# Store of the layer-1 normalised features to DRAM in the prepare stage: which engine issues it, from which buffer, and the semaphores around it

A Trainium2 kernel in raw Bass, reviewed for correctness before it was run.

## The reference

~~~python
import numpy as np
import jax
import jax.numpy as jnp
def _softmax(x, axis=-1):
    return jax.nn.softmax(x, axis=axis)
def _gelu(x):
    return jax.nn.gelu(x, approximate=True)
def _silu(x):
    return jax.nn.silu(x)
def _sigmoid(x):
    return jax.nn.sigmoid(x)
def _layernorm(x, axis=-1, eps=1e-05):
    m = jnp.mean(x, axis=axis, keepdims=True)
    v = jnp.var(x, axis=axis, keepdims=True)
    return (x - m) / jnp.sqrt(v + eps)
def _scatter_add(tgt, idx, src, axis=0):
    return tgt.at[idx].add(src)
def _segment_sum(src, seg, n):
    return jax.ops.segment_sum(src, seg, n)
kernel_name = 'mk_gnn_preln_d2_gnn_r8_29ce80'
def setup_inputs(seed: int=0):
    np.random.seed(seed)
    _w = jnp.asarray
    def _rec_inputs():
        import jax
        import jax.numpy as jnp
        _gk = jax.random.key(seed)
        x = -0.0009044 + 1 * jax.random.normal(jax.random.fold_in(_gk, 1), (12500, 32), jnp.float32)
        _s = jax.random.randint(jax.random.fold_in(_gk, 2), (200000,), 0, 12500, jnp.int32)
        _d = jax.random.randint(jax.random.fold_in(_gk, 3), (200000,), 0, 12500, jnp.int32)
        _loop = jnp.arange(12500, dtype=jnp.int32)
        src = jnp.concatenate([_s, _d, _loop])
        dst = jnp.concatenate([_d, _s, _loop])
        _o = jnp.argsort(dst, stable=True)
        src = src[_o]
        dst = dst[_o]
        edge_attr_2 = -5.09086e-05 + 0.577461 * jax.random.normal(jax.random.fold_in(_gk, 12), (412500, 2), jnp.float32)
        edge_type_16 = jax.random.randint(jax.random.fold_in(_gk, 14), (412500,), 0, 16, jnp.int32)
        edge_weight1 = jax.random.uniform(jax.random.fold_in(_gk, 15), (412500, 1), jnp.float32, 0.0, 1)
        return (x, src, dst, edge_attr_2, edge_type_16, edge_weight1)
    x, src, dst, edge_attr_2, edge_type_16, edge_weight1 = _rec_inputs()
    def _L0_gnn_setup():
        import jax, jax.numpy as jnp
        import numpy as np
        N_NODES = 6250
        N_EDGES = 200000
        F_IN = 32
        F_OUT = 32
        BASIS = (4, 4)
        def _tent_basis(u, n):
            centers = jnp.linspace(-1.0, 1.0, n, dtype=u.dtype)
            h = 2.0 / (n - 1)
            return jnp.maximum(0.0, 1.0 - jnp.abs(u[:, None] - centers[None, :]) / h)
        key = jax.random.key(seed)
        k1, k2, k3, k4, k5 = jax.random.split(key, 5)
        x = jax.random.normal(k1, (N_NODES, F_IN), dtype=jnp.float32)
        edge_attr = jax.random.uniform(k2, (N_EDGES, 2), dtype=jnp.float32, minval=-1.0, maxval=1.0)
        weight = jax.random.uniform(k3, (*BASIS, F_IN, F_OUT), dtype=jnp.float32, minval=-0.05, maxval=0.05)
        src = jax.random.randint(k4, (N_EDGES,), 0, N_NODES)
        tgt = jax.random.randint(k5, (N_EDGES,), 0, N_NODES)
        edge_index = jnp.stack([tgt, src], axis=0).astype(jnp.int64)
        return {'x': x, 'edge_attr': edge_attr, 'weight': weight, 'edge_index': edge_index}
    _L0_gnn_all = _L0_gnn_setup()
    _L0_gnn_in = {k: v for k, v in _L0_gnn_all.items() if k in ('weight',)}
    del _L0_gnn_all
    def _L1_gnn_setup():
        import jax, jax.numpy as jnp
        import numpy as np
        N = 12500
        E = 200000
        IN = 32
        OUT = 32
        R = 16
        B = 8
        key = jax.random.key(seed)
        k = jax.random.split(key, 7)
        inputs = jax.random.normal(k[0], (N, IN), jnp.float32)
        weight = jax.random.normal(k[1], (B, IN, OUT), jnp.float32) * (1.414 * (2.0 / (IN + OUT)) ** 0.5)
        w_comp = jax.random.normal(k[2], (R, B), jnp.float32) * (1.414 * (2.0 / (R + B)) ** 0.5)
        norm = jax.random.uniform(k[3], (E, 1), jnp.float32)
        src = jax.random.randint(k[4], (E,), 0, N)
        dst = jax.random.randint(k[5], (E,), 0, N)
        rel_type = jax.random.randint(k[6], (E,), 0, R)
        return {'inputs': inputs, 'weight': weight, 'w_comp': w_comp, 'norm': norm, 'src': src, 'dst': dst, 'rel_type': rel_type}
    _L1_gnn_all = _L1_gnn_setup()
    _L1_gnn_in = {k: v for k, v in _L1_gnn_all.items() if k in ('weight', 'w_comp')}
    del _L1_gnn_all
    return {'x': x, 'src': src, 'dst': dst, 'edge_attr_2': edge_attr_2, 'edge_type_16': edge_type_16, 'edge_weight1': edge_weight1, 'L0_gnn_weight': _L0_gnn_in['weight'], 'L1_gnn_weight': _L1_gnn_in['weight'], 'L1_gnn_w_comp': _L1_gnn_in['w_comp']}
def reference(x, src, dst, edge_attr_2, edge_type_16, edge_weight1, L0_gnn_weight, L1_gnn_weight, L1_gnn_w_comp):
    import jax
    import jax.numpy as jnp
    def _L0_gnn_ref(x, edge_attr, weight, edge_index):
        import jax, jax.numpy as jnp
        import numpy as np
        N_NODES = 6250
        N_EDGES = 200000
        F_IN = 32
        F_OUT = 32
        BASIS = (4, 4)
        def _tent_basis(u, n):
            centers = jnp.linspace(-1.0, 1.0, n, dtype=u.dtype)
            h = 2.0 / (n - 1)
            return jnp.maximum(0.0, 1.0 - jnp.abs(u[:, None] - centers[None, :]) / h)
        k1, k2, f_in, f_out = weight.shape
        n_nodes = x.shape[0]
        bu = _tent_basis(edge_attr[:, 0], k1)
        bv = _tent_basis(edge_attr[:, 1], k2)
        basis = (bu[:, :, None] * bv[:, None, :]).reshape(-1, k1 * k2)
        xj = x[edge_index[1]]
        w2 = weight.reshape(k1 * k2, f_in, f_out)
        msg = basis[:, 0:1] * (xj @ w2[0])
        for k in range(1, k1 * k2):
            msg = msg + basis[:, k:k + 1] * (xj @ w2[k])
        out = jax.ops.segment_sum(msg, edge_index[0], num_segments=n_nodes)
        return out
    def _L1_gnn_ref(inputs, weight, w_comp, norm, src, dst, rel_type):
        import jax, jax.numpy as jnp
        import numpy as np
        N = 12500
        E = 200000
        IN = 32
        OUT = 32
        R = 16
        B = 8
        n, in_feat = inputs.shape
        num_bases, _, out_feat = weight.shape
        w = jnp.matmul(w_comp, weight.reshape(in_feat, num_bases, out_feat))
        w = w.reshape(-1, in_feat, out_feat)
        h_rel = jnp.einsum('ni,rio->nro', inputs, w)
        msg = h_rel[src, rel_type] * norm
        h = jax.ops.segment_sum(msg, dst, num_segments=n)
        return h
    edge_index = jnp.stack([src, dst])
    h = jnp.maximum(_layernorm(x, axis=-1), 0.0)
    x = x + _L0_gnn_ref(h, edge_attr_2, L0_gnn_weight, edge_index)
    h = jnp.maximum(_layernorm(x, axis=-1), 0.0)
    x = x + _L1_gnn_ref(h, L1_gnn_weight, L1_gnn_w_comp, edge_weight1, src, dst, edge_type_16)
    return x
_drawn_inputs = setup_inputs
def setup_inputs(seed=0):
    import zlib
    import numpy as np
    out = dict(_drawn_inputs(seed))
    spreads = {}
    factors = {}
    for name, (base, spread) in spreads.items():
        noise = np.random.default_rng([zlib.crc32(name.encode()), seed]).standard_normal(out[name].shape)
        drawn = base * np.exp(spread * noise) if base else spread * noise
        out[name] = jnp.asarray(drawn.astype(out[name].dtype))
    for name, factor in factors.items():
        out[name] = (out[name] * factor).astype(out[name].dtype)
    return out
~~~

## The kernel before

This version passed the check below.

Parts that the change does not touch are left out, as marked.

~~~python
from contextlib import ExitStack
import numpy as np
import concourse.bass as bass
from concourse import mybir
ALU = mybir.AluOpType
ACT = mybir.ActivationFunctionType
AX = mybir.AxisListType.X
F32 = mybir.dt.float32
I32 = mybir.dt.int32
BF16 = mybir.dt.bfloat16
P = 128
FEAT = 32
NODES = 12500
EDGES = 412500
RELS = 16
BASES = 8
GRID = 4
EPS = 1e-5
TILES = -(-NODES // P)
LAST_ROWS = NODES - (TILES - 1) * P
GROUP = 7
GROUPS = TILES // GROUP
GCOLS = GROUP * FEAT
assert GROUPS * GROUP == TILES and GROUPS % 2 == 0
QUARTERS = 4
PER_PART = 4
BLOCK = P * PER_PART
TILES_PER_BLOCK = QUARTERS * PER_PART
BLOCKS = 2 * -(-EDGES // (2 * QUARTERS * BLOCK))
QEDGES = BLOCKS * BLOCK
PADDED = QUARTERS * QEDGES
assert PADDED >= EDGES
REC = 8
R_DST, R_SRC, R_TYPE, R_ATTR, R_NORM = 0, 1, 2, 3, 5
STAGE_CHUNKS = 14
STAGE_COLS = EDGES // P // STAGE_CHUNKS
STAGED = P * STAGE_CHUNKS * STAGE_COLS
TAIL_COLS = (PADDED - STAGED) // P
TAIL_ROWS, TAIL_REST = divmod(EDGES - STAGED, TAIL_COLS)
assert TAIL_COLS * P + STAGED == PADDED and STAGE_CHUNKS == GROUPS
ORDER_PARTS = 125
ORDER_COLS = EDGES // ORDER_PARTS
assert ORDER_COLS * ORDER_PARTS == EDGES
SPAN = 132
PART_SPANS = ORDER_COLS // SPAN
assert PART_SPANS * SPAN == ORDER_COLS
NODE_ROWS = TILES * P
ACC_WORDS = (NODE_ROWS + P) // P * FEAT
ZERO_STORES = 32
ZERO_WORDS = PADDED * FEAT // P // ZERO_STORES
assert ZERO_WORDS * ZERO_STORES * P == PADDED * FEAT and ZERO_WORDS >= ACC_WORDS
COPIES = 8
COPY_SET = 4
ADD_SET = 2
ADD_SETS = COPIES // ADD_SET
ADD_ROUNDS = TILES_PER_BLOCK // COPIES
TAB2_NODE = RELS * FEAT
W_COLS = GRID * GRID * FEAT
W_BANKS = 4
def gnn_kernel(nc, x, src, dst, edge_attr, edge_type, edge_weight, w_basis, w_rel, w_comp, out):
    records = nc.dram_tensor("records", [PADDED + 1, REC], I32)
    h_table = nc.dram_tensor("h_table", [NODE_ROWS, FEAT], F32)
    placed = nc.dram_tensor("placed", [PADDED + NODE_ROWS, FEAT], F32)
    starts = nc.dram_tensor("starts", [QUARTERS, FEAT], F32)
    accs = [nc.dram_tensor(f"acc{n}", [NODE_ROWS + P, FEAT], F32) for n in range(COPIES)]
    table2 = nc.dram_tensor("table2", [TILES * P * RELS, FEAT], F32)
    sums = nc.dram_tensor("sums", [PADDED + 1, FEAT], F32)
    with ExitStack() as ctx:
        def sb(name, shape, dt=F32):
            return ctx.enter_context(nc.sbuf_tensor(name, shape, dt))
        def sem(name):
            return ctx.enter_context(nc.semaphore(name))
# ... lines 73 to 88 left out
        prepare(nc, x, src, dst, edge_attr, edge_type, edge_weight, w_basis, w_rel, w_comp,
                records, sums, accs, x_sb, ident, w1_sb, w2_sb, node_id, last_edge, local_id,
                group_base, eps_sb, spare_row, ident_b, in_order, lower, fours, limits,
                h_table, placed)
        ordered_scatter_loop(nc, in_order, records, h_table, placed, starts, accs, ident, ident_b, w1_sb,
                             spare_row, fours, limits)
        any_order_loop(nc, 1, in_order, records, h_table, accs, ident, w1_sb, spare_row, lower)
        update_nodes(nc, accs, table2, x_sb, ident, w2_sb, eps_sb)
        ordered_edge_loop(nc, in_order, records, table2, sums, ident, ident_b)
# ... lines 98 to 105 left out
LN_STEPS = 5
def ln_group(nc, dve, ln, xg, j, h, ln_step, var_ready, std_ready, h_ready):
    b = j * LN_STEPS
    dve.sem_inc(ln_step, 1)
    xg3 = xg.rearrange("p (t f) -> p t f", f=FEAT)
    nc.vector.tensor_reduce(ln["total"][:], xg3, AX, ALU.add).then_inc(ln_step, 1)
    dve.wait_ge(ln_step, b + 2)
    nc.vector.scalar_tensor_tensor(
        out=ln["cent"][:], in0=ln["total"][:].unsqueeze(2).to_broadcast([P, GROUP, FEAT]),
        scalar=-1.0 / FEAT, in1=xg3, op0=ALU.mult, op1=ALU.add).then_inc(ln_step, 1)
    dve.wait_ge(ln_step, b + 3)
    nc.vector.tensor_tensor(ln["square"][:], ln["cent"][:], ln["cent"][:], ALU.mult).then_inc(ln_step, 1)
    dve.wait_ge(ln_step, b + 4)
    nc.vector.tensor_reduce(ln["var"][:, h, :], ln["square"][:], AX, ALU.add).then_inc(var_ready, 1)
    dve.wait_ge(std_ready, j + 1)
    nc.vector.reciprocal(ln["rstd"][:], ln["std"][:, h, :]).then_inc(ln_step, 1)
    dve.wait_ge(ln_step, b + 5)
    nc.vector.scalar_tensor_tensor(
        out=ln["h"][:, h, :].rearrange("p (t f) -> p t f", f=FEAT), in0=ln["cent"][:], scalar=0.0,
        in1=ln["rstd"][:].unsqueeze(2).to_broadcast([P, GROUP, FEAT]),
        op0=ALU.max, op1=ALU.mult).then_inc(h_ready, 1)
    dve.wait_ge(h_ready, j + 1)
def turn_and_multiply(nc, pe, ln, ps_t, ps_w, ht, w_sb, ident, j, h, first,
                      h_ready, turned, ht_ready, product, evacuated):
    pe.wait_ge(h_ready, j + 1)
    if not first:
        pe.wait_ge(ht_ready, j - 1)
    nc.tensor.transpose(ps_t[h][:, 0:P], ln["h"][:, h, 0:P], ident[:])
    nc.tensor.transpose(ps_t[h][0:GCOLS - P, P:2 * P], ln["h"][:, h, P:GCOLS], ident[:]).then_inc(turned, 1)
    pe.wait_ge(ht_ready, j + 1)
    for k in range(GROUP):
# ... lines 137 to 139 left out
        nc.tensor.matmul(ps_w[k % W_BANKS][:], ht[rows, h, k // 4, :], w_sb[rows, :],
                         start=True, stop=True).then_inc(product, 1)
def root(nc, act, ln, eps_sb, j, h, var_ready, std_ready):
    act.wait_ge(var_ready, j + 1)
    nc.scalar.activation(ln["std"][:, h, :], ln["var"][:, h, :], ACT.Sqrt, bias=eps_sb[:],
                         scale=1.0 / FEAT).then_inc(std_ready, 1)
def table_rows(nc, act, ln, ps_t, ps_w, ht, rows_sb, eps_sb, table, j, h, first, more,
               var_ready, std_ready, turned, ht_ready, product, evacuated, stored):
    act.wait_ge(turned, j + 1)
# ... lines 149 to 152 left out
    if more:
        root(nc, act, ln, eps_sb, j + 1, 1 - h, var_ready, std_ready)
    words = TAB2_NODE
    for k in range(GROUP):
# ... lines 157 to 163 left out
        act.dma_start(
            bass.AP(table, n * P * words, [[words, P], [1, words]]),
            rows_sb[:, k, 0:words]).then_inc(stored[k], 16)
def prepare(nc, x, src, dst, edge_attr, edge_type, edge_weight, w_basis, w_rel, w_comp,
            records, sums, accs, x_sb, ident, w1_sb, w2_sb, node_id, last_edge, local_id,
            group_base, eps_sb, spare_row, ident_b, in_order, lower, fours, limits,
                h_table, placed):
    with ExitStack() as ctx:
        def sb(name, shape, dt=F32):
            return ctx.enter_context(nc.sbuf_tensor(name, shape, dt))
        def ps(name, shape=(P, 512)):
            return ctx.enter_context(nc.psum_tensor(name, list(shape), F32))
        sems = []
        def sem(name):
            sems.append(nc.alloc_semaphore(name))
            return sems[-1]
        ln = ln_buffers(sb)
        zero_rows = sb("zero_rows", [P, ZERO_WORDS])
        spare_int = sb("spare_int", [P, 1], I32)
# ... lines 183 to 214 left out
        upto = sb("upto", [P, 1 + TILES])
        shift = sb("shift", [P, P])
        wrap = sb("wrap", [P, P])
        has = sb("has", [P, TILES])
        edge = sb("edge", [P, 2, TILES])
        quarter = sb("quarter", [P, 2, TILES])
        row = sb("row", [P, 2, TILES])
        spare = sb("spare", [P, 2, TILES])
        first_row = sb("first_row", [P, TILES], I32)
        h_all = sb("h_all", [P, TILES * FEAT])
        place_row = sb("place_row", [P, 2, GROUP], I32)
        place_h = sb("place_h", [P, 2, GROUP, FEAT])
        dst_all = sb("dst_all", [P, ORDER_COLS + 1], I32)
        falls = sb("falls", [P, ORDER_COLS])
        n_falls = sb("n_falls", [P, 1])
        ones = sb("ones", [P, P])
        ordered = sb("ordered", [P, 1])
        wr_sb = sb("wr_sb", [BASES, 2 * RELS, FEAT])
        wct = sb("wct", [BASES, RELS])
        wct_pad = sb("wct_pad", [BASES, 2, P])
        ps_spans, ps_a, ps_b = ps("ps_spans"), ps("ps_a"), ps("ps_b")
        x_pad, x_in, w_in = sem("x_pad"), sem("x_in"), sem("w_in")
        raw_in = [sem(f"raw_in{i}") for i in range(2)]
        rec_out = [sem(f"rec_out{i}") for i in range(2)]
        rec_zero, rec_made = sem("rec_zero"), sem("rec_made")
        tail_zero, tail_in, tail_made, tail_out = sem("tail_zero"), sem("tail_in"), sem("tail_made"), sem("tail_out")
        const_step, ident_ready = sem("const_step"), sem("ident_ready")
        ln_step, var_ready, std_ready, h_ready = sem("ln_step"), sem("var_ready"), sem("std_ready"), sem("h_ready")
        h_stored = [sem(f"h_stored{h}") for h in range(2)]
        zero_ready, acc_zeroed = sem("zero_ready"), sem("acc_zeroed")
        spans_marked, spans_counted = sem("spans_marked"), sem("spans_counted")
        wrel_ready, setup, search = sem("wrel_ready"), sem("setup"), sem("search")
        idx_ready, span_used = sem("idx_ready"), sem("span_used")
        span_got = [sem(f"span_got{i}") for i in range(2)]
        before_ready = sem("before_ready")
        pool_waited = sem("pool_waited")
        inside_step = sem("inside_step")
        counted = sem("counted")
        order_set, order_in, order_step, order_ready = sem("order_set"), sem("order_in"), sem("order_step"), sem("order_ready")
        h_kept, place_zeroed, place_ready = sem("h_kept"), sem("place_zeroed"), sem("place_ready")
        placed_out = [sem(f"placed_out{h}") for h in range(2)]
        raw = [(raw_dst, dst, 1), (raw_src, src, 1), (raw_type, edge_type, 1),
               (raw_attr, edge_attr, 2), (raw_norm, edge_weight, 1)]
        tail = [(t_dst, dst, 1), (t_src, src, 1), (t_type, edge_type, 1), (t_attr, edge_attr, 2),
                (t_norm, edge_weight, 1)]
        with nc.Block() as block:
            @block.sync
            def _(sp):
                sp.wait_ge(order_set, 1)
                sp.dma_start(dst_all[0:ORDER_PARTS - 1, :],
                             bass.AP(dst.tensor, 0, [[ORDER_COLS, ORDER_PARTS - 1], [1, ORDER_COLS + 1]])
                             ).then_inc(order_in, 16)
                sp.dma_start(dst_all[ORDER_PARTS - 1:ORDER_PARTS, 0:ORDER_COLS],
                             bass.AP(dst.tensor, (ORDER_PARTS - 1) * ORDER_COLS, [[ORDER_COLS, 1], [1, ORDER_COLS]])
                             ).then_inc(order_in, 16)
                whole = (TILES - 1) * P
                sp.wait_ge(x_pad, 1)
                sp.dma_start(x_sb[:, 0:(TILES - 1) * FEAT].rearrange("p (t f) -> p t f", f=FEAT),
                             x[0:whole, :].rearrange("(t p) f -> p t f", p=P)).then_inc(x_in, 16)
                sp.dma_start(x_sb[0:LAST_ROWS, (TILES - 1) * FEAT:], x[whole:NODES, :]).then_inc(x_in, 16)
                for v in range(GRID):
                    sp.dma_start(w1_sb[FEAT * v:FEAT * v + FEAT, :].rearrange("i (u o) -> i u o", o=FEAT),
                                 w_basis[:, v, :, :].rearrange("u i o -> i u o")).then_inc(w_in, 16)
                sp.dma_start(wr_sb[:], bass.AP(w_rel.tensor, 0, [[FEAT, BASES], [BASES * FEAT, 2 * RELS], [1, FEAT]])
                             ).then_inc(w_in, 16)
                with nc.allow_non_contiguous_dma("128 words"):
                    sp.dma_start(wct[:], w_comp.rearrange("r b -> b r")).then_inc(w_in, 16)
                def load(c, h):
                    for tile, array, width in raw:
                        n = width * STAGE_COLS
                        sp.dma_start(tile[:, h, :], bass.AP(array.tensor, c * n, [[n * STAGE_CHUNKS, P], [1, n]])
                                     ).then_inc(raw_in[h], 16)
                def store(c, h):
                    sp.wait_ge(rec_made, c + 1)
                    n = REC * STAGE_COLS
                    sp.dma_start(bass.AP(records, REC + c * n, [[n * STAGE_CHUNKS, P], [1, n]]),
                                 rec[:, h, :, :].rearrange("p e r -> p (e r)")).then_inc(rec_out[h], 16)
                load(0, 0)
                load(1, 1)
                with sp.Fori(0, STAGE_CHUNKS // 2 - 1) as i:
                    for h in range(2):
                        store(2 * i + h, h)
                        load(2 * i + h + 2, h)
                for h in range(2):
                    store(STAGE_CHUNKS - 2 + h, h)
                sp.wait_ge(tail_zero, 5)
                for tile, array, width in tail:
                    n = width * TAIL_COLS
                    sp.dma_start(tile[0:TAIL_ROWS, :], bass.AP(array.tensor, width * STAGED, [[n, TAIL_ROWS], [1, n]])
                                 ).then_inc(tail_in, 16)
                    sp.dma_start(tile[TAIL_ROWS:TAIL_ROWS + 1, 0:width * TAIL_REST],
                                 bass.AP(array.tensor, width * STAGED + TAIL_ROWS * n, [[n, 1], [1, width * TAIL_REST]])
                                 ).then_inc(tail_in, 16)
                sp.wait_ge(tail_made, 8)
                sp.dma_start(bass.AP(records, REC * (STAGED + 1), [[REC * TAIL_COLS, P], [1, REC * TAIL_COLS]]),
                             t_rec[:, :, :].rearrange("p e r -> p (e r)")).then_inc(tail_out, 16)
                sp.dma_start(bass.AP(records, 0, [[REC, 1], [1, REC]]), lead[:]).then_inc(tail_out, 16)
                sp.dma_start(bass.AP(sums, PADDED * FEAT, [[FEAT, 1], [1, FEAT]]), zeros[:]).then_inc(tail_out, 16)
                sp.wait_ge(tail_out, 48)
                for h in range(2):
                    sp.wait_ge(rec_out[h], 16 * (STAGE_CHUNKS // 2))
            @block.gpsimd
            def _(pool):
                nc.gpsimd.memset(ident[:], 0.0).then_inc(const_step, 1)
                nc.gpsimd.memset(shift[:], 0.0).then_inc(const_step, 1)
                nc.gpsimd.memset(wrap[:], 0.0).then_inc(const_step, 1)
                nc.gpsimd.memset(fours[:], 0.0).then_inc(const_step, 1)
                nc.gpsimd.memset(lower[:], 1.0).then_inc(const_step, 1)
                pool.wait_ge(const_step, 5)
                for half in range(2):
                    nc.gpsimd.iota(fours[half * P // 2:(half + 1) * P // 2, half:half + 1].bitcast(I32),
                                   pattern=[[0, 1]], base=(127 + 64) << 23, channel_multiplier=-(2 << 23)
                                   ).then_inc(const_step, 1)
                    pool.wait_ge(const_step, 6 + half)
                nc.gpsimd.affine_select(out=ident[:], in_=ident[:], compare_op=ALU.not_equal, fill=1.0,
                                        base=0, pattern=[[-1, P]], channel_multiplier=1)
                nc.gpsimd.affine_select(out=shift[:], in_=shift[:], compare_op=ALU.not_equal, fill=1.0,
                                        base=1, pattern=[[-1, P]], channel_multiplier=1)
                nc.gpsimd.affine_select(out=wrap[:], in_=wrap[:], compare_op=ALU.not_equal, fill=1.0,
                                        base=1 - P, pattern=[[-1, P]], channel_multiplier=1)
                nc.gpsimd.iota(id_int[:], pattern=[[P, TILES]], base=0, channel_multiplier=1)
                nc.gpsimd.iota(column[:], pattern=[[1, P]], base=0, channel_multiplier=0)
                nc.gpsimd.iota(tile_base[:], pattern=[[P, TILES]], base=0, channel_multiplier=0)
                nc.gpsimd.iota(local_int[:], pattern=[[1, GROUP * P]], base=0, channel_multiplier=0)
                nc.gpsimd.iota(spare_int[:], pattern=[[0, 1]], base=NODE_ROWS, channel_multiplier=1)
                nc.gpsimd.affine_select(out=lower[:], in_=lower[:], compare_op=ALU.is_gt, fill=0.0,
                                        base=0, pattern=[[-1, P]], channel_multiplier=1)
                nc.gpsimd.iota(base_int[:], pattern=[[-GROUP * P, GROUPS]], base=0,
# ... lines 343 to 388 left out
            def _(dve):
# ... lines 390 to 415 left out
                hi = first_hi[0:ORDER_PARTS, :].unsqueeze(2).to_broadcast(wide)
                bases = tile_base[0:ORDER_PARTS, :].unsqueeze(1).to_broadcast(wide)
                nc.vector.tensor_tensor(in_tile[0:ORDER_PARTS, :, :], hi, bases, ALU.is_equal)
                nc.vector.tensor_tensor(in_lower[0:ORDER_PARTS, :, :], hi, bases, ALU.is_lt).then_inc(spans_marked, 1)
                nc.vector.tensor_tensor(falls[0:ORDER_PARTS, :], dst_all[0:ORDER_PARTS, 1:],
                                        dst_all[0:ORDER_PARTS, 0:ORDER_COLS], ALU.is_lt).then_inc(order_step, 1)
                dve.wait_ge(order_step, 1)
                nc.vector.tensor_reduce(n_falls[0:ORDER_PARTS, :], falls[0:ORDER_PARTS, :], AX, ALU.add
                                        ).then_inc(order_step, 1)
                dve.wait_ge(spans_counted, 1)
                nc.vector.tensor_scalar(span_no[:], ps_spans[:, 0:TILES], -1.0, 0.0, ALU.add, ALU.max).then_inc(search, 1)
                dve.wait_ge(search, 1)
                nc.vector.tensor_scalar(span_base[:], span_no[:], float(SPAN), None, ALU.mult).then_inc(search, 1)
                def indices(i, h):
                    nodes = bass.ds((2 * i + h) * GROUP, GROUP)
                    nc.vector.tensor_copy(ids[:, h, :], node_id[:, nodes])
                    nc.vector.tensor_copy(span_idx[:, h, :], span_no[:, nodes]).then_inc(idx_ready, 1)
                indices(0, 0)
                indices(0, 1)
                dve.wait_ge(w_in, 96)
                for par in range(2):
                    last = nc.vector.tensor_copy(
                        wct_pad[:, par, :].rearrange("b (g q r) -> b g q r", g=4, q=2)[:, :, par, :],
                        wct[:].unsqueeze(1).to_broadcast([BASES, 4, RELS]))
                last.then_inc(setup, 1)
                dve.wait_ge(x_in, 32)
                def normalise(j, h, first):
                    if not first:
                        dve.wait_ge(h_stored[h], 16 * (j - h) // 2)
                    ln_group(nc, dve, ln, x_sb[:, bass.ds(j * GCOLS, GCOLS)], j, h, ln_step,
                             var_ready, std_ready, h_ready)
                dve.wait_ge(wrel_ready, 1)
                nc.vector.tensor_copy(w2_sb[:], ps_a[:]).then_inc(setup, 1)
                dve.wait_ge(setup, 8)
                dve.wait_ge(rec_zero, 1)
                def make(i, h, first):
                    dve.wait_ge(raw_in[h], 80 * i + 80)
                    if not first:
                        dve.wait_ge(rec_out[h], 16 * i)
                    r = rec[:, h, :, :]
                    rf = r.bitcast(F32)
                    nc.vector.tensor_copy(r[:, :, R_DST], raw_dst[:, h, :])
                    nc.vector.tensor_copy(r[:, :, R_SRC], raw_src[:, h, :])
                    nc.vector.tensor_copy(r[:, :, R_TYPE], raw_type[:, h, :])
                    nc.vector.tensor_copy(rf[:, :, R_ATTR:R_ATTR + 2],
                                          raw_attr[:, h, :].rearrange("p (e a) -> p e a", a=2))
                    nc.vector.tensor_copy(rf[:, :, R_NORM], raw_norm[:, h, :]).then_inc(rec_made, 1)
                for h in range(2):
                    normalise(h, h, True)
                    make(0, h, True)
                def count_inside(i, h):
                    j = 2 * i + h
                    dve.wait_ge(span_got[h], 16 * GROUP * (i + 1))
                    for k in range(GROUP):
                        last = nc.vector.tensor_scalar(
                            hits[:], span_dst[:, h, k, :], ids[:, h, k:k + 1], 0.0, ALU.is_le, ALU.add,
                            accum_out=inside[:, h, k:k + 1])
# ... lines 473 to 515 left out
                nc.vector.tensor_tensor(first_row[:], row[:, 0, :], spare[:, 0, :], ALU.add)
                nc.vector.tensor_tensor(last_edge[:], row[:, 1, :], spare[:, 1, :], ALU.add).then_inc(counted, 1)
                dve.wait_ge(counted, GROUPS + QUARTERS + 3)
                dve.wait_ge(h_kept, GROUPS)
                def fill(i, h, first):
                    j = 2 * i + h
                    if not first:
                        dve.wait_ge(placed_out[h], 16 * GROUP * i)
                    nc.vector.tensor_copy(place_row[:, h, :], first_row[:, bass.ds(j * GROUP, GROUP)])
                    nc.vector.tensor_copy(place_h[:, h, :, :].rearrange("p t f -> p (t f)"),
                                          h_all[:, bass.ds(j * GCOLS, GCOLS)]).then_inc(place_ready, 1)
                fill(0, 0, True)
                fill(0, 1, True)
                with dve.Fori(1, GROUPS // 2) as i:
                    for h in range(2):
                        fill(i, h, False)
            @block.scalar
            def _(act):
                act.wait_ge(zero_ready, 1)
                act.wait_ge(x_in, 32)
                act.wait_ge(order_in, 32)
                for acc in accs:
                    act.dma_start(bass.AP(acc, 0, [[ACC_WORDS, P], [1, ACC_WORDS]]), zero_rows[:, 0:ACC_WORDS]
                                  ).then_inc(acc_zeroed, 16)
                with act.Fori(0, ZERO_STORES) as z:
                    act.dma_start(bass.AP(placed, z * (P * ZERO_WORDS), [[ZERO_WORDS, P], [1, ZERO_WORDS]]), zero_rows[:]
                                  ).then_inc(place_zeroed, 16)
                act.wait_ge(setup, 1)
                def store_h(j, h):
                    act.wait_ge(h_ready, j + 1)
                    nc.scalar.copy(h_all[:, bass.ds(j * GCOLS, GCOLS)], ln["h"][:, h, :]).then_inc(h_kept, 1)
                    act.wait_ge(h_kept, j + 1)
                    act.dma_start(bass.AP(h_table, j * (GROUP * P * FEAT), [[FEAT, P], [P * FEAT, GROUP], [1, FEAT]]),
                                  ln["h"][:, h, :].rearrange("p (t f) -> p t f", f=FEAT)).then_inc(h_stored[h], 16)
                with act.Fori(0, GROUPS // 2) as i:
                    for h in range(2):
                        root(nc, act, ln, eps_sb, 2 * i + h, h, var_ready, std_ready)
                        store_h(2 * i + h, h)
                for h in range(2):
                    act.wait_ge(h_stored[h], 16 * (GROUPS // 2))
                act.wait_ge(acc_zeroed, 16 * COPIES)
            @block.tensor
            def _(pe):
                pe.wait_ge(ident_ready, 1)
                pe.wait_ge(spans_marked, 2)
                for r in range(PART_SPANS):
                    nc.tensor.matmul(ps_spans[:, 0:TILES], not_past[0:ORDER_PARTS, r, :], in_tile[0:ORDER_PARTS, r, :],
                                     start=(r == 0), stop=False)
                    mm = nc.tensor.matmul(ps_spans[:, 0:TILES], ones_b[0:ORDER_PARTS, :], in_lower[0:ORDER_PARTS, r, :],
                                          start=False, stop=(r == PART_SPANS - 1))
                mm.then_inc(spans_counted, 1)
                pe.wait_ge(setup, 7)
                pe.wait_ge(w_in, 96)
                wr = wr_sb[:].rearrange("b (r q) o -> b q r o", q=2)
                nc.tensor.matmul(ps_a[:], wct_pad[:, 0, :], wr[:, 0, :, :], start=True, stop=False)
                nc.tensor.matmul(ps_a[:], wct_pad[:, 1, :], wr[:, 1, :, :], start=False, stop=True
                                 ).then_inc(wrel_ready, 1)
                pe.wait_ge(setup, 8)
                pe.wait_ge(order_step, 2)
                nc.tensor.matmul(ps_a[:, 0:1], ones[0:ORDER_PARTS, :], n_falls[0:ORDER_PARTS, :], start=True, stop=True
                                 ).then_inc(order_ready, 1)
                pe.wait_ge(counted, GROUPS)
                nc.tensor.matmul(ps_b[:, 0:TILES], shift[:], upto[:, 1:], start=True, stop=False)
                nc.tensor.matmul(ps_b[:, 0:TILES], wrap[:], upto[:, 0:TILES], start=False, stop=True
                                 ).then_inc(before_ready, 1)
        nc.clear_and_free_semaphores(sems)
        nc.all_engine_barrier()
def group_first(group):
# ... lines 584 to 587 left out
def ordered_scatter_loop(nc, in_order, records, h_table, placed, starts, accs, ident, ident_b, w1_sb, spare_row,
                         fours, limits):
    groups = TILES_PER_BLOCK // COPY_SET
    ROW = FEAT + 2
    with ExitStack() as ctx:
        def sb(name, shape, dt=F32):
            return ctx.enter_context(nc.sbuf_tensor(f"{name}_s", shape, dt))
        def ps(name):
            return ctx.enter_context(nc.psum_tensor(f"{name}_s", [P, BLOCK], F32))
        def sem(name):
            return ctx.enter_context(nc.semaphore(f"{name}_s"))
# ... lines 599 to 637 left out
        PREP, TARGET = 7, 4
# ... lines 639 to 649 left out
        with nc.Block() as block:
            @block.sync
            def _(sp):
                with sp.If(sp.value_load(in_order[0:1, 0:1]) > 0):
                    def load(t, h):
                        sp.dma_start(
                            rec[:, h, :, :, :].rearrange("p q e r -> p q (e r)"),
                            bass.AP(records, t * (BLOCK * REC),
                                    [[PER_PART * REC, P], [QEDGES * REC, QUARTERS], [1, (PER_PART + 1) * REC]])
                        ).then_inc(rec_in[h], 16)
                        words = TILES_PER_BLOCK * FEAT
                        sp.dma_start(h_in[:, h, :, :].rearrange("p e c -> p (e c)"),
                                     bass.AP(placed, t * (P * words), [[words, P], [1, words]])).then_inc(placed_in[h], 16)
                    def reload(i, h):
                        t = 2 * i + h
# ... lines 665 to 672 left out
            def _(pool):
                with pool.If(pool.value_load(in_order[0:1, 0:1]) > 0):
                    nc.gpsimd.iota(centre_int[:], pattern=[[1, GRID]], base=0, channel_multiplier=0).then_inc(setup, 1)
                    with nc.allow_non_contiguous_dma("four words"):
                        pool.dma_start(start_int[:], bass.AP(records, REC + R_DST, [[QEDGES * REC, QUARTERS], [1, 1]])
                                       ).then_inc(start_in, 16)
                    pool.wait_ge(start_in, 16)
                    pool.indirect_dma_start(out=start_row[:], out_offset=None, in_=h_table.ap(),
                                            in_offset=bass.IndirectOffsetOnAxis(ap=start_int[:], axis=0)
                                            ).then_inc(start_in, 16)
# ... lines 683 to 685 left out
                    with nc.allow_non_contiguous_dma("128 words"):
                        pool.dma_start(start_col[:], bass.AP(starts, 0, [[1, P], [1, 1]])).then_inc(start_in, 16)
                    def scatter(i, h):
                        t = 2 * i + h
# ... lines 690 to 967 left out
def ordered_edge_loop(nc, in_order, records, table, sums, ident, ident_b):
    with ExitStack() as ctx:
        def sb(name, shape, dt=F32):
            return ctx.enter_context(nc.sbuf_tensor(f"{name}_e", shape, dt))
        def ps(name):
            return ctx.enter_context(nc.psum_tensor(f"{name}_e", [P, BLOCK], F32))
        def sem(name):
            return ctx.enter_context(nc.semaphore(f"{name}_e"))
# ... lines 976 to 994 left out
        with nc.Block() as block:
            @block.sync
            def _(sp):
                with sp.If(sp.value_load(in_order[0:1, 0:1]) > 0):
                    def load(t, h):
                        sp.dma_start(
                            rec[:, h, :, :, :].rearrange("p q e r -> p q (e r)"),
                            bass.AP(records, t * (BLOCK * REC),
                                    [[PER_PART * REC, P], [QEDGES * REC, QUARTERS], [1, (PER_PART + 1) * REC]])
                        ).then_inc(rec_in[h], 16)
                    def store(t, h):
                        sp.wait_ge(sum_ready, t + 1)
                        words = TILES_PER_BLOCK * FEAT
                        sp.dma_start(bass.AP(sums, t * (P * words), [[words, P], [1, words]]), turned_sb[:, h, :]
                                     ).then_inc(stored[h], 16)
                    load(0, 0)
# ... lines 1011 to 1147 left out
def any_order_loop(nc, layer, in_order, records, table, accs, ident, w1_sb, spare_row, lower):
    groups = TILES_PER_BLOCK // COPY_SET
    with ExitStack() as ctx:
        def sb(name, shape, dt=F32):
            return ctx.enter_context(nc.sbuf_tensor(f"{name}_g{layer}", shape, dt))
        def ps(name):
            return ctx.enter_context(nc.psum_tensor(f"{name}_g{layer}", [P, BLOCK], F32))
        def sem(name):
            return ctx.enter_context(nc.semaphore(f"{name}_g{layer}"))
# ... lines 1157 to 1188 left out
        PREP, TARGET = 5, 3
        with nc.Block() as block:
            @block.sync
            def _(sp):
                with sp.If(sp.value_load(in_order[0:1, 0:1]) == 0):
                    def load(t, h):
                        sp.dma_start(
                            rec[:, h, :, :, :].rearrange("p q e r -> p q (e r)"),
                            bass.AP(records, t * (BLOCK * REC) + REC,
                                    [[PER_PART * REC, P], [QEDGES * REC, QUARTERS], [1, PER_PART * REC]])
                        ).then_inc(rec_in[h], 16)
# ... lines 1200 to 1463 left out
def update_nodes(nc, accs, table2, x_sb, ident, w2_sb, eps_sb):
    with ExitStack() as ctx:
        def sb(name, shape, dt=F32):
            return ctx.enter_context(nc.sbuf_tensor(f"{name}_u", shape, dt))
        def ps(name):
            return ctx.enter_context(nc.psum_tensor(f"{name}_u", [P, 512], F32))
        def sem(name):
            return ctx.enter_context(nc.semaphore(f"{name}_u"))
        parts = sb("parts", [P, 2, COPIES, GCOLS])
        total = sb("total", [P, GCOLS])
        ln = ln_buffers(sb)
        ht = sb("ht", [P, 2, 2, P])
        rows_sb = sb("rows_sb", [P, GROUP, TAB2_NODE])
# ... lines 1477 to 1483 left out
        with nc.Block() as block:
            @block.sync
            def _(sp):
                def load(i, h, first):
# ... lines 1488 to 1490 left out
                    for n, acc in enumerate(accs):
                        sp.dma_start(parts[:, h, n, :].rearrange("p (t f) -> p t f", f=FEAT),
                                     bass.AP(acc, j * (GROUP * P * FEAT), [[FEAT, P], [P * FEAT, GROUP], [1, FEAT]])
                                     ).then_inc(parts_in[h], 16)
                load(0, 0, True)
# ... lines 1496 to 1500 left out
            def _(dve):
                def update(i, h, first):
# ... lines 1503 to 1510 left out
                    if not first:
                        dve.wait_ge(turned, j - 1)
                    ln_group(nc, dve, ln, xg, j, h, ln_step, var_ready, std_ready, h_ready)
                update(0, 0, True)
                update(0, 1, True)
# ... lines 1516 to 1519 left out
            def _(pe):
                def group(j, h, first):
                    turn_and_multiply(nc, pe, ln, ps_t, ps_w, ht, w2_sb, ident, j, h, first,
                                      h_ready, turned, ht_ready, product, evacuated)
                group_first(group)
# ... lines 1525 to 1528 left out
            def _(act):
                def group(j, h, first, more=True):
                    table_rows(nc, act, ln, ps_t, ps_w, ht, rows_sb, eps_sb, table2, j, h, first, more,
                               var_ready, std_ready, turned, ht_ready, product, evacuated, stored)
                root(nc, act, ln, eps_sb, 0, 0, var_ready, std_ready)
                group_first(group)
                with act.Fori(1, GROUPS // 2 - 1) as i:
# ... lines 1536 to 1541 left out
def ordered_finish(nc, in_order, records, sums, x_sb, last_edge, local_id, group_base, carry_id,
                   out):
    with ExitStack() as ctx:
        def sb(name, shape, dt=F32):
            return ctx.enter_context(nc.sbuf_tensor(f"{name}_n", shape, dt))
        def ps(name):
            return ctx.enter_context(nc.psum_tensor(f"{name}_n", [P, 512], F32))
        def sem(name):
            return ctx.enter_context(nc.semaphore(f"{name}_n"))
        K = QUARTERS - 1
# ... lines 1552 to 1566 left out
        with nc.Block() as block:
            @block.sync
            def _(sp):
                with sp.If(sp.value_load(in_order[0:1, 0:1]) > 0):
                    sp.dma_start(ends_dst[:].rearrange("k a r -> k (a r)"),
                                 bass.AP(records, QEDGES * REC, [[QEDGES * REC, K], [1, 2 * REC]])).then_inc(ends_in, 16)
                    sp.dma_start(ends_sum[:], bass.AP(sums, QUARTERS * (QEDGES - 1) * FEAT, [[FEAT, K], [1, FEAT]])
                                 ).then_inc(ends_in, 16)
                    def store(i, h, tiles):
                        j = 2 * i + h
                        sp.wait_ge(x_ready, j + 1)
                        sp.dma_start(
                            bass.AP(out.tensor, j * (GROUP * P * FEAT), [[FEAT, P], [P * FEAT, tiles], [1, FEAT]]),
                            new_x[:, h, 0:tiles * FEAT].rearrange("p (t f) -> p t f", f=FEAT)
                        ).then_inc(out_stored[h], 16)
# ... lines 1582 to 1677 left out
def any_order_finish(nc, in_order, accs, x, x_sb, out):
    with ExitStack() as ctx:
        def sb(name, shape, dt=F32):
            return ctx.enter_context(nc.sbuf_tensor(f"{name}_f", shape, dt))
        def sem(name):
            return ctx.enter_context(nc.semaphore(f"{name}_f"))
# ... lines 1684 to 1689 left out
        with nc.Block() as block:
            @block.sync
            def _(sp):
                with sp.If(sp.value_load(in_order[0:1, 0:1]) == 0):
# ... lines 1694 to 1696 left out
                    def load(i, h, first):
# ... lines 1698 to 1700 left out
                        for n, acc in enumerate(accs):
                            sp.dma_start(parts[:, h, n, :].rearrange("p (t f) -> p t f", f=FEAT),
                                         bass.AP(acc, j * (GROUP * P * FEAT), [[FEAT, P], [P * FEAT, GROUP], [1, FEAT]])
                                         ).then_inc(parts_in[h], 16)
                    load(0, 0, True)
# ... lines 1706 to 1731 left out
_INS = ["x", "src", "dst", "edge_attr_2", "edge_type_16", "edge_weight1", "L0_gnn_weight", "L1_gnn_weight",
        "L1_gnn_w_comp"]
def kernel(**inputs):
# ... lines 1735 to 1738 left out
    for name in _INS:
        a = np.ascontiguousarray(inputs[name])
        arrays[f"in_{name}"] = a
        args.append(nc.dram_tensor(f"in_{name}", a.shape, mybir.dt.from_np(a.dtype), kind="ExternalInput").ap())
    out = nc.dram_tensor("out", (NODES, FEAT), F32, kind="ExternalOutput").ap()
# ... lines 1744 to 1747 left out
~~~

## The change

The normalised rows `h` already had to be copied by ScalarE into the resident buffer `h_all`, so `h_table` can be filled from there in one large transfer instead of fourteen small ones out of the double buffer `ln["h"]`. The sync engine issues that store once all fourteen copies are counted on `h_kept`, and waits for it before the block ends. ScalarE no longer stops for its own copy or issues DMAs in its loop. VectorE may reuse a half of `ln["h"]` as soon as the copy has read it, without waiting for a DRAM write.

~~~diff
--- before.py
+++ after.py
@@ -239,9 +239,9 @@
         rec_zero, rec_made = sem("rec_zero"), sem("rec_made")
         tail_zero, tail_in, tail_made, tail_out = sem("tail_zero"), sem("tail_in"), sem("tail_made"), sem("tail_out")
         const_step, ident_ready = sem("const_step"), sem("ident_ready")
         ln_step, var_ready, std_ready, h_ready = sem("ln_step"), sem("var_ready"), sem("std_ready"), sem("h_ready")
-        h_stored = [sem(f"h_stored{h}") for h in range(2)]
+        h_stored = sem("h_stored")
         zero_ready, acc_zeroed = sem("zero_ready"), sem("acc_zeroed")
         spans_marked, spans_counted = sem("spans_marked"), sem("spans_counted")
         wrel_ready, setup, search = sem("wrel_ready"), sem("setup"), sem("search")
         idx_ready, span_used = sem("idx_ready"), sem("span_used")
@@ -296,8 +296,11 @@
                         store(2 * i + h, h)
                         load(2 * i + h + 2, h)
                 for h in range(2):
                     store(STAGE_CHUNKS - 2 + h, h)
+                sp.wait_ge(h_kept, GROUPS)
+                sp.dma_start(bass.AP(h_table, 0, [[FEAT, P], [P * FEAT, TILES], [1, FEAT]]),
+                             h_all[:].rearrange("p (t f) -> p t f", f=FEAT)).then_inc(h_stored, 16)
                 sp.wait_ge(tail_zero, 5)
                 for tile, array, width in tail:
                     n = width * TAIL_COLS
                     sp.dma_start(tile[0:TAIL_ROWS, :], bass.AP(array.tensor, width * STAGED, [[n, TAIL_ROWS], [1, n]])
@@ -310,8 +313,9 @@
                              t_rec[:, :, :].rearrange("p e r -> p (e r)")).then_inc(tail_out, 16)
                 sp.dma_start(bass.AP(records, 0, [[REC, 1], [1, REC]]), lead[:]).then_inc(tail_out, 16)
                 sp.dma_start(bass.AP(sums, PADDED * FEAT, [[FEAT, 1], [1, FEAT]]), zeros[:]).then_inc(tail_out, 16)
                 sp.wait_ge(tail_out, 48)
+                sp.wait_ge(h_stored, 16)
                 for h in range(2):
                     sp.wait_ge(rec_out[h], 16 * (STAGE_CHUNKS // 2))
             @block.gpsimd
             def _(pool):
@@ -440,9 +444,9 @@
                 last.then_inc(setup, 1)
                 dve.wait_ge(x_in, 32)
                 def normalise(j, h, first):
                     if not first:
-                        dve.wait_ge(h_stored[h], 16 * (j - h) // 2)
+                        dve.wait_ge(h_kept, j - 1)
                     ln_group(nc, dve, ln, x_sb[:, bass.ds(j * GCOLS, GCOLS)], j, h, ln_step,
                              var_ready, std_ready, h_ready)
                 dve.wait_ge(wrel_ready, 1)
                 nc.vector.tensor_copy(w2_sb[:], ps_a[:]).then_inc(setup, 1)
@@ -540,20 +544,15 @@
                 with act.Fori(0, ZERO_STORES) as z:
                     act.dma_start(bass.AP(placed, z * (P * ZERO_WORDS), [[ZERO_WORDS, P], [1, ZERO_WORDS]]), zero_rows[:]
                                   ).then_inc(place_zeroed, 16)
                 act.wait_ge(setup, 1)
-                def store_h(j, h):
+                def keep_h(j, h):
                     act.wait_ge(h_ready, j + 1)
                     nc.scalar.copy(h_all[:, bass.ds(j * GCOLS, GCOLS)], ln["h"][:, h, :]).then_inc(h_kept, 1)
-                    act.wait_ge(h_kept, j + 1)
-                    act.dma_start(bass.AP(h_table, j * (GROUP * P * FEAT), [[FEAT, P], [P * FEAT, GROUP], [1, FEAT]]),
-                                  ln["h"][:, h, :].rearrange("p (t f) -> p t f", f=FEAT)).then_inc(h_stored[h], 16)
                 with act.Fori(0, GROUPS // 2) as i:
                     for h in range(2):
                         root(nc, act, ln, eps_sb, 2 * i + h, h, var_ready, std_ready)
-                        store_h(2 * i + h, h)
-                for h in range(2):
-                    act.wait_ge(h_stored[h], 16 * (GROUPS // 2))
+                        keep_h(2 * i + h, h)
                 act.wait_ge(acc_zeroed, 16 * COPIES)
             @block.tensor
             def _(pe):
                 pe.wait_ge(ident_ready, 1)
~~~

## The check

The check is the build for the chip, then a run in the instruction-level simulator with its race detector on. The run must end, and the outputs must be finite and agree with the reference within bounds. The ways it can end:

A. it passes
B. a data race: two accesses to the same memory (SBUF, PSUM or DRAM) that nothing orders, a PSUM bank conflict among them
C. a semaphore race: a wait that different increments can meet, or an increment or clear that is not ordered with a wait and can change what the wait sees
D. deadlock or hang: instructions wait on each other for ever, whether the build finds the cycle, the simulator stops, or the run times out
E. NaN or inf turns up in an output or on the way
F. wrong values: finite, but they differ from the reference by more than the check allows
G. a read of memory that was never written or still holds another tile's data, or an access out of bounds
H. the build refuses the kernel: no space, an operand or instruction that the hardware rules do not allow, or a check of the builder such as low-precision accumulation
I. the chip stops the program with an error

## The review, before the run

Figures used: TILES = 98, GROUP = 7, GROUPS = STAGE_CHUNKS = 14, GCOLS = 224. `h_all` is therefore 128 x 3136 words, and `h_table` has 12544 rows.

**Reuse of `ln["h"]`.** VectorE writes half `h` for group j. After the change its only reader in this block is ScalarE's copy.
- The buffer is free once the copy of group j-2 has run. That copy raises `h_kept` to j-1, and the code waits `dve.wait_ge(h_kept, j - 1)`. For j = 2 this is 1 and for j = 13 it is 12, both exact.
- The copy of group j-1 may be in flight too. All increments of `h_kept` come from one in-order engine, so copy j-1 cannot stand in for copy j-2.
- `turn_and_multiply` relies on the same form with `pe.wait_ge(ht_ready, j - 1)`, so the loop expression also builds.

**The wait ScalarE lost.** It ordered the copy before a DMA from the same bytes, and that DMA is gone.
- The next ScalarE instruction writes the other half of `ln["std"]`.
- `std[h]` is rewritten only after `act.wait_ge(var_ready, j + 1)`. VectorE reaches that increment after waiting out the reciprocal two groups earlier through `ln_step` b+5.
- `var[h]` is covered by VectorE's wait on `std_ready`.

**`h_all`.** ScalarE writes fourteen disjoint slices. The new DMA reads them after `sp.wait_ge(h_kept, GROUPS)`. VectorE's `fill` reads them after its own `dve.wait_ge(h_kept, GROUPS)`. Two readers do not conflict, and nothing in the shown code writes the buffer again. All 98 tiles are covered, so no unwritten bytes are read.

**`h_table`.** The old address was j·7·4096 + t·4096 + p·32 + f. The new one is T·4096 + p·32 + f with T = 7j + t, which is identical. The last element is 127·32 + 97·4096 + 31 = 401407, the end of the tensor. The gather that reads `h_table` comes in the next stage, and `sp.wait_ge(h_stored, 16)` completes the write before the block ends and `h_all` is freed.

**DMA legality.** There are 128 x 98 = 12544 runs of 128 bytes, or 784 per engine over 16 engines. This is far below the 65,535 limit in the Trainium skill's "DMA: Bandwidth & Descriptors". The load of `x_sb` already has the mirrored shape with 97 tiles on the same queue.

**Semaphores.** `h_stored` gets one DMA of 16 and one wait of 16. It is made by `sem`, so it is in `sems` and cleared after its wait. `h_kept` reaches 14 and is never asked for more.

**Deadlock, the least trusted place.** The sync engine now stops for `h_kept` = 14 before it issues the tail loads. If VectorE handled the tail before its last `normalise`, both would wait for ever, and the middle of VectorE's program is not shown.
- The tail loads already came after `store(13)`, which needs `rec_made` = 14. Any VectorE work on those loads therefore already had to follow all fourteen `make` calls.
- The prologue pairs `normalise(h, h, True)` with `make(0, h, True)`, and the assertion `STAGE_CHUNKS == GROUPS` points to one shared loop. Normalise 13 then lies beside or before the last `make`.
- ScalarE's part needs `zero_ready`, `x_in`, `order_in`, `setup` and VectorE's signals. None of these comes from the tail.

**Leftover references.** A remaining `h_stored[h]` in unshown code would fail at build. The three shown uses are all converted. GpSimd's placing works from `place_h` and `placed`, so it has no evident need of that semaphore.

**Numerics.** The copy is fp32 to fp32, so `h_table` receives the same values. Padding rows come from padded `x_sb`, as before.

Chances: A 93, B 2, C 1, D 2, E 0.3, F 0.5, G 0.4, H 0.7, I 0.1.

Forecast: A.

## The result

The version passed the check.

## Which parts matter

Each of these was run through the same check:

- the change without its part at lines 300 to 300 (from `sp.wait_ge(tail_zero, 5)`) of the kernel before: deadlocked ("DeadlockException: Deadlock detected! / simulate(): machine quiescent with 5 timeline(s) still parked — deadlock: /   core 0 I-153: parked on SemWait { wait: SyncWait { sync_type: semaphore, id: 119, ant_name: Some("h_stored"), wait_mode: sem_ge_imm, wait_value: Some(16), wait_reg: None }, receive_overhead_ns: 0 }")

## Why

The version passes because each order that the old stores gave is given again by a count on `h_kept` or `h_stored`. GROUPS is 14 and TILES is 98.

**Reuse of `ln["h"]`.** VectorE writes half h for group j, and group j-2 used the same half.
- The only reader left in the shown part of this block is `nc.scalar.copy(h_all[:, bass.ds(j * GCOLS, GCOLS)], ln["h"][:, h, :])`, which raises `h_kept` by one. After the copy of group j-2 the count is j-1.
- VectorE waits `dve.wait_ge(h_kept, j - 1)`: 1 for j = 2 and 12 for j = 13. All increments come from one ScalarE stream in group order.
- A wait of j - 2 would be 0 for j = 2 and would not itself cover that copy. The write of `ln["h"]` would still come after `dve.wait_ge(std_ready, j + 1)`, and ScalarE issues `root` for group j behind the copy of group j-1, so by the printed order that signal covers the copy too. A wait of j + 1 would never be met, because copy j needs `h_ready` from that same group. Neither was run.

**The dropped `act.wait_ge(h_kept, j+1)`.** Before the change `normalise` waited for the DMA, and this wait made the DMA's completion cover the copy's read as well. VectorE now waits on the copy directly, so nothing is lost.

**`h_all` into `h_table`.** `sp.wait_ge(h_kept, GROUPS)` lets the transfer start only after all 14 copies, which fill 14 x 224 = 3136 columns.
- A smaller number would allow a read of slices that are still being written or were never written (not run).
- The new pattern puts tile T = 7j + t at T·4096 + p·32 + f, where the old stores put it.
- VectorE's `fill` also only reads `h_all`.

**Supply of `h_stored`.** The run with a part left out decides this point. In the sync program the order is: `store` of the last chunks, wait for `h_kept`, DMA into `h_table` with `then_inc(h_stored, 16)`, tail loads, `sp.wait_ge(tail_out, 48)`, `sp.wait_ge(h_stored, 16)`.
- Without the inserted wait and DMA nothing raises `h_stored`. The sync engine comes to its later wait and parks there for ever, which is what the message shows for "h_stored" with `wait_value: Some(16)`.
- The message counts five parked timelines but prints only this wait.

**End of the stage.** The same wait ends the transfer before `nc.clear_and_free_semaphores(sems)` and `nc.all_engine_barrier()`. The gather from `h_table` belongs to the next stage. Without any wait that covers the transfer, the gather or the clear could meet a DMA in flight (not run).

**Deadlock through the new place in the sync program.** The wait for `h_kept` stands before the tail loads. If VectorE needed those loads before its last `normalise`, the two would wait on each other.
- The final `store` already needed `rec_made` = 14 at that place, so tail work already had to follow the last `make`.
- VectorE's main loop is left out. That the last `normalise` does not depend on the tail is shown by the passing run, which got beyond this wait.

**What is not settled.** The left-out part removed the `h_kept` wait and the DMA together, so no run shows what either does alone. No run tries a value other than `j - 1`.

## On a chip

A pass in the simulator does not show that one large store is faster than fourteen. The Trainium skill's "DMA: Bandwidth & Descriptors" gives 512 B as the least size for line rate, and the code still writes runs of 32 words, 128 B each. The same page supports `h_stored` at 16 as proof that the data has landed; no chip run is shown.

## The review in hindsight

The forecast of A was right. Two main steps were the count for the double buffer, "For j = 2 this is 1 and for j = 13 it is 12, both exact", and the semaphore line, "`h_stored` gets one DMA of 16 and one wait of 16". The run with the DMA left out confirms the second: with that one supplier gone, the wait parks for ever.

The review chose deadlock in the sync program as the least trusted place and closed it as far as it could, by noting that `store(13)` already needed `rec_made` = 14 there. The remaining step, that normalise 13 lies beside or before the last `make`, was inferred from the prologue and `STAGE_CHUNKS == GROUPS`. It was marked as resting on code not shown. The pass shows that no cycle arose there, not where normalise 13 lies.

Of the removed ScalarE wait the review says that it "ordered the copy before a DMA from the same bytes", which is right. Both are reads; what the order gave was that the DMA's completion, for which `normalise` waited, stood for the copy too. The review does not name a second order on the same buffer: the write of `ln["h"]` waits on `std_ready`, which ScalarE raises for group j behind the copy of group j-1.

## What to carry to other kernels

When a transfer moves to another engine's program, count its semaphore anew: the run without the moved DMA parked for ever on the one wait that it alone supplied. List the readers of the old source buffer that remain, and check that the next writer is ordered after every one of them, with each count worked out for the first and last trip. Then read the new issuer's program in order, and ask what its added wait now holds back and whether the engine it waits for needs any of that.
